# A change to a kernel

A Trainium2 kernel in raw Bass for eight cores. Each change is traced through the code before it is run; then its result is given, and at the end why.

## The inputs

From the reference program:

~~~python
kernel_name = 'mk_seq_postln_d1_jaxref_1024_0f7295'
~~~

The reference program's inputs, by name, type and shape, before any split over the cores:

~~~text
L0_attn_x: float32 [8, 4096, 1024]
L0_attn_Wq: float32 [1024, 1024]
L0_attn_bq: float32 [1024]
L0_attn_Wk: float32 [1024, 1024]
L0_attn_bk: float32 [1024]
L0_attn_Wv: float32 [1024, 1024]
L0_attn_bv: float32 [1024]
L0_attn_Wo: float32 [1024, 1024]
L0_attn_bo: float32 [1024]
L0_ffn_router_indices: int32 [2048, 2]
L0_ffn_routing_weights: float32 [2048, 8]
L0_ffn_gate_up_proj: float32 [8, 1024, 2048]
L0_ffn_gate_up_proj_bias: float32 [8, 2048]
L0_ffn_down_proj: float32 [8, 1024, 1024]
L0_ffn_down_proj_bias: float32 [8, 1024]
~~~

## The kernel

This version passes the check below. Parts that the changes do not touch are left out, as marked.

~~~python
import contextlib
import numpy as np
import ml_dtypes
import concourse.bass as bass
import concourse.mybir as mybir
from concourse.bass_utils import run_bass_kernel_spmd
F32 = mybir.dt.float32
BF16 = mybir.dt.bfloat16
I32 = mybir.dt.int32
AF = mybir.ActivationFunctionType
ALU = mybir.AluOpType
AX = mybir.AxisListType
# ... lines 13 to 18 left out
EPS = 1e-5
# ... lines 20 to 23 left out
class Unit:
    def __init__(self, kind, a=0, b=0, c=0, d=0):
        self.kind, self.a, self.b, self.c, self.d = kind, a, b, c, d
        self.u = self.i = self.slot = self.rope = -1
class Order:
    def __init__(self):
        self.steps = []
        self.slots = []
        self.begin = {}
# ... lines 33 to 39 left out
    def proj(self, n):
        if n < 16:
            out = [Unit("K", n)]
            if n % 4 == 3:
                out.append(Unit("Q2", n // 4))
        else:
            out = [Unit("K", n), Unit("Q", n)]
        return out + [Unit("V", n, 0), Unit("V", n, 1)]
    def s1_side(self, s):
        return [Unit("S1", s, p, qt, c) for p in range(2) for qt in range(2) for c in range(2 * qt + 2)]
    def s1_main(self, s):
        j = 7 - (s - 4) % 8
        return [Unit("S1", s, p, qt, c) for p in range(2) for qt in range(4) for c in range(j + 1)]
    def s1_chunk(self, s, c):
        return [Unit("S1", s, p, qt, c) for p in range(2) for qt in range(4)]
    def build(self):
# ... lines 56 to 62 stand in the diff
                j = 7 - (s - 4) % 8
                order = [4 * c + i for c in range(j - 1, -1, -1) for i in range(4)] + [4 * j + i for i in range(4)]
                kts = [order] * 4
            n = 4 * len(kts[0])
# ... lines 67 to 72 stand in the diff
                for kt in kts[h]:
                    self.steps.append((s, h, kt, kt == kts[h][0], kt == kts[h][-1]))
                    self.slots.append((len(self.steps) - 1, at[k]))
                    k += 1
            self.tend[s] = len(self.steps)
        def even(units, lo, hi):
# ... lines 79 to 85 stand in the diff
                pr = [x for n in range(4 * s + 4, 4 * s + 8) for x in self.proj(n)]
                placed += even(pr, 0, 0.7)
                placed += even(self.s1_side(s + 1), 0.75, 1.0)
                if s == 1:
                    placed += [(0.5, Unit("B"))]
            else:
                for n in range(16, 22):
                    f = (n - 16) / 6
# ... lines 94 to 106 stand in the diff
            placed = []
            if m + 9 < 32:
                placed += even(self.proj(16 + m + 9), 0, 0.6)
            if j > 0:
                placed += even(self.s1_main(s + 1), 0, 0.9)
            if g < 3:
                nxt = 4 + 8 * (g + 1)
                if j == 6:
                    placed += even(self.s1_chunk(nxt, 7) + self.s1_chunk(nxt, 6), 0.3, 0.95)
                elif j < 6:
                    placed += even(self.s1_chunk(nxt, j), 0.3, 0.95)
            if m == 0:
                placed += [(0.25, Unit("O", 3, 0)), (0.3, Unit("O", 3, 1))]
            if 1 <= m <= 24:
# ... lines 121 to 127 stand in the diff
        for qt in range(4):
            alone([Unit("O", 35, qt)])
            for _ in range(3):
                self.slots.append((None, []))
        for _ in range(6):
            self.slots.append((None, []))
    def number(self):
        self.units = []
        count = {}
        self.find = {}
        self.rope_at, self.late = {}, {}
        ropes = 0
        for k, (_, units) in enumerate(self.slots):
# ... lines 141 to 149 left out
        self.maxdone = {}
# ... lines 151 to 153 left out
        self.max_order = sorted(self.maxdone, key=lambda y: self.maxdone[y].u)
        self.max_count = {y: i + 1 for i, y in enumerate(self.max_order)}
def qbuf(s):
    return 3 if s >= 4 and (s - 4) % 8 == 0 else s % 3
def qturn(s):
    if qbuf(s) == 3:
        return (s - 4) // 8
    return sum(1 for x in range(s) if qbuf(x) == qbuf(s))
def mbuf(s):
    return 2 if s >= 4 and (s - 4) % 8 == 0 else s % 2
INPUTS = {
    "xT": ([8, 128, 4096], F32), "x": ([SEQ, D], F32),
    "x0T": ([4, 128, 4096], F32), "xqT": ([128, 2048], F32), "xq": ([NQ2, D], F32),
    "wk": ([4, 128, 2048], F32), "wq": ([4, 128, 2048], F32), "wv": ([4, 128, 2048], F32),
    "wo": ([128, 8192], F32),
    "bk": ([128, 8], F32), "bq": ([128, 8], F32), "bv": ([128, 8], F32), "bo": ([1, D], F32),
    "gu": ([NE, 8, 128, 2048], F32), "dn": ([NE, 4, 128, 2048], F32),
    "bgu": ([128, 128], F32), "dnb": ([NE, D], F32),
    "ridx": ([128, 4], I32), "rw": ([128, 16], F32),
# ... lines 173 to 179 stand in the diff
    nc = bass.Bass("TRN2", target_bir_lowering=False)
    es = contextlib.ExitStack()
    io = {n: nc.dram_tensor(n, shape, dt, kind="ExternalInput").ap() for n, (shape, dt) in INPUTS.items()}
    out_d = nc.dram_tensor("out", [SEQ, D], F32, kind="ExternalOutput").ap()
    outf_d = nc.dram_tensor("out_ffn", [NQ2, D], F32, kind="ExternalOutput").ap()
    def dram(name, shape, dt):
# ... lines 186 to 192 stand in the diff
    def sb(name, shape, dt):
        return es.enter_context(nc.sbuf_tensor(name, shape, dt))
    def sem(name):
        return es.enter_context(nc.semaphore(name))
    KP = sb("KP", [128, NSLOT * 4 * 512], BF16)
    VP = sb("VP", [128, NSLOT * 4 * 384], BF16)
    QP = sb("QP", [128, 4 * 4 * 512], BF16)
    XT = [sb(f"XT{i}", [128, 4096], BF16) for i in range(2)]
    WK = [sb(f"WK{i}", [128, 2048], BF16) for i in range(2)]
    WQ = [sb(f"WQ{i}", [128, 2048], BF16) for i in range(2)]
    WV = [sb(f"WV{i}", [128, 2048], BF16) for i in range(2)]
    TAB = [sb(f"TAB{i}", [128, 1536], BF16) for i in range(2)]
    TABQ = sb("TABQ", [128, 768], BF16)
    P = [sb(f"P{i}", [128, 512], BF16) for i in range(3)]
    EO = sb("EO", [128, 1024], BF16)
    T = sb("T", [128, 2048], BF16)
    ST = [sb(f"ST{i}", [128, 1024], BF16) for i in range(2)]
    CT = [sb(f"CT{i}", [128, 512], BF16) for i in range(2)]
    REC = sb("REC", [128, 512], F32)
    FW = sb("FW", [128, 8192], BF16)
    BIASB = sb("BIASB", [128, 1024], F32)
    XN = [sb(f"XN{i}", [128, 1024], F32) for i in range(3)]
    HB = sb("HB", [128, 4096], BF16)
    ACC = sb("ACC", [128, 2048], F32)
    FT = sb("FT", [128, 1024], BF16)
    SG = sb("SG", [128, 256], F32)
    MASKD = sb("MASKD", [128, 128], BF16)
    TRINEG = sb("TRINEG", [128, 128], BF16)
# ... lines 221 to 227 stand in the diff
    RIDX = sb("RIDX", [128, 4], I32)
    RW = sb("RW", [128, 16], F32)
# ... lines 230 to 236 stand in the diff
    G1, U1, GL = FT[:, 0:256], FT[:, 256:512], FT[:, 512:768]
    WO = FW[:, :].rearrange("p (k c) -> p k c", k=8)
    S2 = [es.enter_context(nc.psum_tensor(f"S2_{i}", [128, 512], F32)) for i in range(2)]
    CTX = [es.enter_context(nc.psum_tensor(f"CTX{i}", [128, 512], F32)) for i in range(2)]
    AUX = [es.enter_context(nc.psum_tensor(f"AUX{i}", [128, 1024], F32)) for i in range(2)]
    kp = KP[:, :].rearrange("p (s h c) -> p s h c", s=NSLOT, h=4)
# ... lines 243 to 251 stand in the diff
    s_wk = [sem(f"wk{i}") for i in range(2)]
# ... lines 253 to 266 stand in the diff
    s_os = [sem(f"os{i}") for i in range(3)]
    s_fw = [sem(f"fw{i}") for i in range(4)]
    s_h1d, s_h1t = sem("h1_st"), sem("h1_t")
    s_dnb = [sem(f"dnb{i}") for i in range(2)]
    s_of = sem("of_st")
    s_u, s_s2, s_pv = sem("unit"), sem("scores"), sem("ctx")
# ... lines 273 to 284 stand in the diff
    def last_unit_of_w(wi):
        return od.find[("V", 4 * wi + 3 if wi < 4 else 16 + 8 * (wi - 4) + 7, 1, 0, 0)]
    def sname(n):
        return 4 + n - 16
    def pe_bank(e, x):
# ... lines 290 to 292 left out
        if y.kind == "S1":
            e.wait_ge(s_mx, y.i + 1)
        elif y.kind in ("K", "Q", "Q2"):
            e.wait_ge(s_eo, 2 * y.rope + 2)
        elif y.kind == "V":
            e.wait_ge(s_va, 2 * y.i + 2)
        elif y.kind == "G":
            e.wait_ge(s_gu, 3 * y.i + 2)
        elif y.kind == "D":
# ... lines 302 to 309 stand in the diff
        aux = AUX[x.u % 2]
        pe_bank(e, x)
        if x.kind == "S1":
            s, p, qt, c = x.a, x.b, x.c, x.d
            n = od.kchunk(s, c)
            e.wait_ge(s_qp[qbuf(s)], 16 * (qturn(s) + 1))
# ... lines 316 to 318 left out
            masked = c >= 2 * qt if s < 4 else c == 7 - (s - 4) % 8
            if s < 4 and x.i == 0:
                e.wait_ge(s_mk, 16)
            for hh in range(2):
# ... lines 323 to 326 left out
                if masked and s < 4:
                    i = e.matmul(aux[:, 512 * hh:512 * (hh + 1)], IDENT[:, :],
                                 MASKS[:, 512 * (c - 2 * qt):512 * (c - 2 * qt + 1)], start=False, stop=True)
                elif masked:
                    i = e.matmul(aux[:, 512 * hh + cols - 128:512 * hh + cols], IDENT[:, :], MASKD[:, :],
                                 start=False, stop=True)
            i.then_inc(s_u, 1)
        elif x.kind in ("K", "Q", "Q2"):
            if x.kind == "Q2":
                wi, nq = x.a, 256
                e.wait_ge(s_xq, 16)
                src = XQ
                e.wait_ge(s_wq[wi % 2], 16 * (wi // 2 + 1))
                w = WQ[wi % 2]
# ... lines 341 to 347 stand in the diff
                    w = WK[wi % 2]
                else:
                    e.wait_ge(s_wq[wi % 2], 16 * (wi // 2 + 1))
                    w = WQ[wi % 2]
            for half in range(2):
                for k in range(8):
                    i = e.matmul(aux[:, 512 * half:512 * half + nq],
                                 w[:, 256 * k + 128 * half:256 * k + 128 * (half + 1)],
                                 src[:, nq * k:nq * (k + 1)], start=(k == 0), stop=(k == 7))
            i.then_inc(s_u, 1)
# ... lines 358 to 364 stand in the diff
                for k in range(8):
# ... lines 366 to 371 stand in the diff
            e.wait_ge(s_wo, 16)
            for half in range(2):
                for k in range(8):
                    i = e.matmul(aux[:, 512 * half:512 * (half + 1)], BVB[:, 128 * k:128 * (k + 1)],
                                 WO[:, k, 512 * half:512 * (half + 1)], start=(k == 0), stop=(k == 7))
            i.then_inc(s_u, 1)
        elif x.kind == "O":
            s, qt = x.a, x.b
            if s < 4:
                e.wait_ge(s_cx, 16)
                cx = CXS.rearrange("p (k c) -> p k c", k=8)
                e.wait_ge(s_wo, 16)
            else:
                e.wait_ge(s_cx, 16 * (s - 28 + 2))
                cx = HB[:, :].rearrange("p (k c) -> p k c", k=8)
# ... lines 387 to 391 left out
            i.then_inc(s_u, 1)
        elif x.kind == "G":
# ... lines 394 to 402 left out
            i.then_inc(s_u, 1)
        else:
# ... lines 405 to 408 left out
            for u in range(2):
                for k in range(8):
                    i = e.matmul(aux[:, 512 * u:512 * u + 256],
                                 INTT[:, 256 * k + 128 * u:256 * k + 128 * (u + 1)],
                                 w[:, 256 * k:256 * (k + 1)], start=(k == 0), stop=(k == 7))
            i.then_inc(s_u, 1)
# ... lines 415 to 418 left out
    def pe_scores(e, t):
        s, h, kt, first, last = od.steps[t]
        n = od.kchunk(s, kt // 4)
# ... lines 422 to 428 stand in the diff
        diag = s < 4 or kt >= 4 * (7 - (s - 4) % 8)
        i = e.matmul(S2[t % 2][:, c0:nq], kp[0:65, n % NSLOT, h, 128 * (kt % 4):128 * (kt % 4 + 1)],
                     qp[0:65, b, h, c0:nq], start=True, stop=not diag)
        if diag and s < 4:
            i = e.matmul(S2[t % 2][:, c0:c0 + 16], IDENT[:, :], SIDENEG[:, :], start=False, stop=True)
        elif diag:
            i = e.matmul(S2[t % 2][:, c0:c0 + 128], IDENT[:, :], TRINEG[:, :], start=False, stop=True)
        i.then_inc(s_s2, 1)
    def pe_ctx(e, t):
        s, h, kt, first, last = od.steps[t]
        n = od.kchunk(s, kt // 4)
        c0, nq = span(s, kt)
        b = 4 * s + h
        if first and b >= 2:
            e.wait_ge(s_norm, b - 1)
        e.wait_ge(s_va, 2 * (2 * n + kt % 4 // 2) + 2)
        e.wait_ge(s_exp, t + 1)
# ... lines 446 to 452 stand in the diff
                while ahead <= t:
                    pe_scores(e, ahead)
                    ahead += 1
                if k + 1 < len(od.slots) and od.slots[k + 1][0] is not None:
# ... lines 457 to 460 left out
            if t is not None:
                pe_ctx(e, t)
    LAG = 2
    rope_at, tail_at, dev_at, scale_at, out_at = {}, {}, {}, {}, {}
    for x in od.units:
# ... lines 466 to 476 stand in the diff
        s, p, qt, c = x.a, x.b, x.c, x.d
        aux = AUX[x.u % 2]
        e.wait_ge(s_u, x.u + 1)
        m = mbuf(s)
        cols = s1_cols(x)
        e.tensor_reduce(mx[:, m, 2 * p:2 * p + 2, qt, c],
                        aux[:, :].rearrange("p (b n) -> p b n", b=2)[:, :, 0:cols],
                        axis=AX.X, op=ALU.max).then_inc(s_mx, 1)
# ... lines 485 to 499 stand in the diff
        r = x.rope
        e.wait_ge(s_eo, 2 * r + 2)
        if x.kind == "Q2":
            nq = 256
            e.wait_ge(s_tabq, 16 * (x.a + 1))
            tab = TABQ
        else:
            nq = 512
# ... lines 508 to 519 left out
        e.tensor_tensor(T[:, 0:2 * nq], EO[:, 0:2 * nq], tab[:, 0:2 * nq], ALU.mult).then_inc(s_rope, 1)
        e.tensor_tensor(T[:, 2 * nq:4 * nq], EO[:, 0:2 * nq], tab[:, nq:3 * nq], ALU.mult).then_inc(s_rope, 1)
        e.wait_ge(s_rope, 3 * r + 2)
        t4 = T[:, 0:4 * nq].rearrange("p (a b c) -> p a b c", a=2, b=2)
        e.tensor_tensor(st[:, 0:2 * nq].rearrange("p (a c) -> p a c", a=2), t4[:, :, 0, :], t4[:, :, 1, :],
                        ALU.subtract).then_inc(s_rope, 1)
    def dve_norm(e, t):
        s, h, kt, first, last = od.steps[t]
# ... lines 528 to 539 stand in the diff
            e.wait_ge(s_cs[sk % 2][k % 2], 16 * (sk // 2 + 1))
        e.wait_ge(s_rec, b + 1)
        e.tensor_tensor(ct[lo:hi, 0:nq], CTX[b % 2][lo:hi, 0:nq], REC[lo:hi, 0:nq],
                        ALU.mult).then_inc(s_norm, 1)
    def dve_glu(e, x):
        aux = AUX[x.u % 2]
        e.wait_ge(s_u, x.u + 1)
# ... lines 547 to 549 left out
        e.tensor_scalar(G1, aux[:, 0:256], BGU[:, col:col + 1], 7.0, ALU.add, ALU.min).then_inc(s_gu, 1)
        e.tensor_scalar(U1, aux[:, 512:768], BGU[:, col + 8:col + 9], 7.0, ALU.add, ALU.min).then_inc(s_gu, 1)
# ... lines 552 to 564 stand in the diff
                               ALU.add, ALU.mult).then_inc(s_int, 1)
    def dve_down(e, x):
        aux = AUX[x.u % 2]
        e.wait_ge(s_u, x.u + 1)
# ... lines 569 to 571 left out
        elif x.i >= 4:
            e.wait_ge(s_da, 2 * x.i - 6)
        for u in range(2):
            a = ACC[:, 1024 * u + 256 * x.b:1024 * u + 256 * (x.b + 1)]
            e.scalar_tensor_tensor(a, aux[:, 512 * u:512 * u + 256], COEF[:, 16 + 8 * u + x.a:17 + 8 * u + x.a],
                                   a, ALU.mult, ALU.add).then_inc(s_da, 1)
# ... lines 578 to 586 left out
    def dve_out(e, x):
        o = x.i
        xn = XN[o % 3]
        e.wait_ge(s_u, x.u + 1)
        e.wait_ge(s_xb, o + 1)
        e.tensor_tensor(xn[:, :], AUX[x.u % 2][:, :], xn[:, :], ALU.add).then_inc(s_oh, 1)
# ... lines 593 to 596 left out
    def dve_scale(e, x):
# ... lines 598 to 601 left out
            e.tensor_tensor(st[:, 14:15], st[:, 14:15], st[:, 18:19], ALU.mult).then_inc(s_lr, 1)
            e.wait_ge(s_lr, lr0(o) + 1)
# ... lines 604 to 610 stand in the diff
            c = COEF[:, 16 + 8 * u:24 + 8 * u]
            e.tensor_scalar(COEF[:, 8 * u:8 * u + 8], IOTA[:, :], COEF[:, 48 + 2 * u:49 + 2 * u], None,
# ... lines 613 to 615 left out
        e.tensor_tensor(COEF[:, 0:16], COEF[:, 0:16], COEF[:, 16:32], ALU.add).then_inc(s_cf, 1)
        e.wait_ge(s_cf, 4)
        e.tensor_tensor(COEF[:, 16:32], COEF[:, 0:16], RW[:, :], ALU.mult).then_inc(s_cf, 1)
# ... lines 619 to 628 stand in the diff
                elif x.kind == "G":
                    dve_glu(e, x)
                elif x.kind == "D":
                    dve_down(e, x)
                elif x.kind == "O":
# ... lines 634 to 646 stand in the diff
                e.wait_ge(s_da, 64)
                for u in range(2):
                    dve_rows(e, ACC[:, 1024 * u:1024 * (u + 1)], STAT[:, 60 + 20 * u:80 + 20 * u], s_fl, 3 * u)
            if k == ffn_slot + 2:
                for u in range(2):
                    st = STAT[:, 60 + 20 * u:80 + 20 * u]
                    e.wait_ge(s_fa, 2 * u + 2)
                    e.scalar_tensor_tensor(st[:, 15:16], st[:, 12:13], -1.0, st[:, 14:15],
# ... lines 655 to 661 stand in the diff
            e.wait_ge(s_u, x.u + 1)
            if x.rope > 0:
                e.wait_ge(s_rope, 3 * x.rope - 1)
            for half in range(2):
                e.activation(EO[:, nq * half:nq * (half + 1)], aux[:, 512 * half:512 * half + nq], AF.Identity,
                             bias=BKQ[:, col + half:col + half + 1]).then_inc(s_eo, 1)
        elif x.kind == "V":
            n, half = x.a, x.b
            e.wait_ge(s_u, x.u + 1)
            if n >= NSLOT:
                e.wait_ge(s_pv, od.tend[od.last_user(n - NSLOT)])
            elif x.i == 0:
                e.wait_ge(s_one, 1)
            for kk in range(2):
# ... lines 676 to 681 stand in the diff
        n = la0(o)
        e.wait_ge(s_ln, 3 * o + 3)
        e.activation(st[:, 16:17], st[:, 13:14], AF.Ln, bias=EPSC[:, 0:1]).then_inc(s_la, 1)
        e.wait_ge(s_la, n + 1)
        if o >= 2:
            e.activation(st[:, 17:18], st[:, 16:17], AF.Exp, scale=-1.0).then_inc(s_la, 1)
        e.activation(st[:, 14:15], st[:, 16:17], AF.Exp, scale=-0.5).then_inc(s_la, 1)
        if o >= 2:
            e.wait_ge(s_la, n + 2)
            e.activation(st[:, 19:20], st[:, 17:18], AF.Ln, scale=-EPS, bias=EPSC[:, 1:2]).then_inc(s_la, 1)
            e.wait_ge(s_la, n + 4)
            e.activation(st[:, 18:19], st[:, 19:20], AF.Exp, scale=-0.5).then_inc(s_la, 1)
    def act_out(e, x):
# ... lines 695 to 700 left out
            dst = XN[o % 3][:, :]
        e.activation(dst, XN[o % 3][:, :], AF.Identity, bias=st[:, 15:16], scale=st[:, 14:15]).then_inc(s_on, 1)
# ... lines 703 to 713 stand in the diff
                c0, nq = span(s, kt)
                e.wait_ge(s_s2, t + 1)
                if t >= 3:
                    e.wait_ge(s_pv, t - 2)
# ... lines 718 to 728 stand in the diff
                act_dev(e, x)
            if k == ffn_slot + 1:
                for u in range(2):
                    st = STAT[:, 60 + 20 * u:80 + 20 * u]
                    e.wait_ge(s_fl, 3 * u + 3)
                    e.activation(st[:, 16:17], st[:, 13:14], AF.Ln, bias=EPSC[:, 0:1]).then_inc(s_fa, 1)
                    e.wait_ge(s_fa, 2 * u + 1)
                    e.activation(st[:, 14:15], st[:, 16:17], AF.Exp, scale=-0.5).then_inc(s_fa, 1)
            if k == ffn_slot + 3:
                for u in range(2):
# ... lines 739 to 741 left out
                    e.activation(a, a, AF.Identity, bias=st[:, 15:16], scale=st[:, 14:15]).then_inc(s_fo, 1)
# ... lines 743 to 745 left out
    def pool_weights(e, wi):
        g = wi % 4
        if wi >= 2:
            e.wait_ge(s_u, last_unit_of_w(wi - 2).u + 1)
        e.dma_start(WK[wi % 2][:, :], io["wk"][g]).then_inc(s_wk[wi % 2], 16)
        e.dma_start(WQ[wi % 2][:, :], io["wq"][g]).then_inc(s_wq[wi % 2], 16)
        e.dma_start(WV[wi % 2][:, :], io["wv"][g]).then_inc(s_wv[wi % 2], 16)
    def pool_bias(e, x):
# ... lines 754 to 757 left out
        e.tensor_tensor(XN[o % 3][:, :], XN[o % 3][:, :], BIASB[:, :], ALU.add).then_inc(s_xb, 1)
    def pool_piece(e, pc):
        ex, i = pc // 12, pc % 12
        if pc >= 4:
            q = pc - 4
            y = od.find[("G", q // 12, q % 12, 0, 0)] if q % 12 < 8 else od.find[("D", q // 12, q % 12 - 8, 0, 0)]
            e.wait_ge(s_u, y.u + 1)
        else:
            e.wait_ge(s_u, od.find[("O", 3, 1, 0, 0)].u + 1)
        src = io["gu"][ex, i] if i < 8 else io["dn"][ex, i - 8]
        e.dma_start(FW[:, 2048 * (pc % 4):2048 * (pc % 4 + 1)], src).then_inc(s_fw[pc % 4], 16)
    def pool_program(e):
# ... lines 770 to 782 stand in the diff
            xcast(i)
        todo = {}
        for wi in range(2, 8):
            todo.setdefault(last_unit_of_w(wi - 2).slot + 1, []).append(("w", wi))
        for x in od.units:
            if x.kind == "O":
                todo.setdefault(max(0, x.slot - 6, xn_slot(x)), []).append(("bias", x))
        side = od.find[("O", 3, 1, 0, 0)].slot
        todo.setdefault(side + 6, []).append(("h1", 0))
        for pc in range(96):
            q = pc - 4
            if q < 0:
                at = side + 7
            else:
                at = (od.find[("G", q // 12, q % 12, 0, 0)] if q % 12 < 8 else
# ... lines 798 to 800 left out
        for k in range(len(od.slots)):
            for what, x in todo.get(k, ()):
# ... lines 803 to 808 left out
                elif what == "wo":
                    e.wait_ge(s_u, last_d.u + 1)
                    e.dma_start(FW[:, :], io["wo"]).then_inc(s_wo, 16)
                else:
# ... lines 813 to 818 left out
                    for ex in range(NE):
                        row = XN[ex % 2]
                        e.wait_ge(s_dnb[ex % 2], 16 * (ex // 2 + 1))
                        for u in range(2):
# ... lines 823 to 825 left out
                            e.tensor_scalar(XN[2][:, :], row[:, :], COEF[:, 16 + 8 * u + ex:17 + 8 * u + ex], None,
                                            ALU.mult).then_inc(s_dt, 1)
                            e.wait_ge(s_dt, 2 * ex + u + 1)
                            e.tensor_tensor(a, XN[2][:, :], a, ALU.add).then_inc(s_dm, 1)
    def sp_x(e, n):
# ... lines 831 to 840 stand in the diff
        e.dma_start(TAB[n % 2][:, :], io["tab"][g, pos]).then_inc(s_tab[n % 2], 16)
    def sp_rope(e, x):
        r = x.rope
        st = ST[r % 2]
        if x.kind == "K":
            n = x.a
            e.wait_ge(s_rope, 3 * r + 3)
            if n >= NSLOT:
                e.wait_ge(s_pv, od.tend[od.last_user(n - NSLOT)])
            else:
                e.wait_ge(s_one, 1)
            for pr in range(2):
                for hh in range(2):
                    e.dma_start(kp[0:64, n % NSLOT, 2 * pr + hh, :],
                                st[64 * hh:64 * (hh + 1), 512 * pr:512 * (pr + 1)]).then_inc(s_kp[n % NSLOT], 16)
        else:
            s, nq = (x.a, 256) if x.kind == "Q2" else (sname(x.a), 512)
            e.wait_ge(s_rope, 3 * r + 3)
            for pr in range(2):
                for hh in range(2):
                    e.dma_start(q_d[s, 2 * pr + hh, 0:64, 0:nq],
                                st[64 * hh:64 * (hh + 1), nq * pr:nq * (pr + 1)]).then_inc(s_qst[s % 4], 16)
    def sp_q(e, s):
        b = qbuf(s)
        nq = 256 if s < 4 else 512
        e.wait_ge(s_qst[s % 4], 64 * (s // 4 + 1))
        e.wait_ge(s_zr, 16)
        old = [y for y in range(s) if qbuf(y) == b]
# ... lines 869 to 891 stand in the diff
        g = s if s < 4 else (s - 4) // 8
        kk = g + 4 * (h // 2)
        e.wait_ge(s_norm, b + 1)
# ... lines 895 to 898 left out
        nq = 256 if s < 4 else 512
        e.dma_start(dst, CT[b // 2 % 2][:, 0:nq]).then_inc(s_cs[s % 2][h // 2], 16)
    def sync_program(e):
        consts = (("maskd", MASKD), ("trineg", TRINEG), ("sideneg", SIDENEG), ("ident", IDENT),
                  ("bgu", BGU), ("bv", BV), ("ridx", RIDX), ("rw", RW), ("iota8", IOTA), ("epsc", EPSC))
        for nm, dst in consts:
# ... lines 905 to 913 stand in the diff
            todo.setdefault(max(0, k), []).append((what, x))
        for n in range(48):
            at(0 if n < 2 else od.find[("V", n - 2, 1, 0, 0)].slot + 3, "x", n)
        for x in od.ropes:
            at(x.slot + LAG + 1, "rope", x)
            if x.kind == "Q2":
                at(x.slot + LAG + 2, "q", x.a)
                if x.a < 3:
                    at(x.slot + LAG + 1, "tabq", x.a + 1)
            elif x.kind == "Q" and x.a == 16:
                at(x.slot + LAG + 3, "q", 4)
            elif x.kind == "Q" and x.a == 17:
                at(x.slot + LAG + 3, "q", 5)
        for s in range(6, 36):
            if qbuf(s) == 3:
# ... lines 929 to 947 stand in the diff
        at(side + 7, "h1t", 0)
        for ex in range(NE):
            at(side + 8 + 8 * ex, "dnb", ex)
        at(ffn_slot + 4, "of", 0)
        for k in range(len(od.slots) + 12):
            for what, x in todo.get(k, ()):
                if what == "x":
                    sp_x(e, x)
                elif what == "rope":
# ... lines 957 to 966 stand in the diff
                    e.wait_ge(s_rope, 3 * od.find[("Q2", x - 1, 0, 0, 0)].rope + 2)
                    e.dma_start(TABQ[:, :], io["tabq"][x]).then_inc(s_tabq, 16)
                elif what == "xn":
# ... lines 970 to 972 left out
                    elif o >= 2:
                        e.wait_ge(s_dm, 16)
                    src = io["xq"][128 * o:128 * (o + 1), :] if o < 2 else \
                        io["x"][512 * (7 - (x.a - 4) % 8) + 128 * x.b:512 * (7 - (x.a - 4) % 8) + 128 * (x.b + 1), :]
                    e.dma_start(XN[o % 3][:, :], src).then_inc(s_xn[o % 3], 16)
                elif what == "cxs":
# ... lines 979 to 984 left out
                elif what == "cx":
# ... lines 986 to 988 left out
                    if s > 28:
                        e.wait_ge(s_u, od.find[("O", s - 1, 3, 0, 0)].u + 1)
                    else:
                        e.wait_ge(s_u, last_d.u + 1)
# ... lines 993 to 999 left out
                elif what == "h1t":
                    e.wait_ge(s_h1d, 32)
                    e.wait_ge(s_u, od.find[("Q2", 3, 0, 0, 0)].u + 1)
# ... lines 1003 to 1005 left out
                elif what == "dnb":
# ... lines 1007 to 1010 left out
                    e.dma_start(XN[x % 2][:, :],
                                io["dnb"][x].partition_broadcast(128)).then_inc(s_dnb[x % 2], 16)
# ... lines 1013 to 1019 left out
    with nc.Block() as blk:
        @blk.tensor
        def _(e):
            tensor_program(e)
        @blk.vector
        def _(e):
            vector_program(e)
        @blk.scalar
        def _(e):
            scalar_program(e)
        @blk.gpsimd
        def _(e):
            pool_program(e)
        @blk.sync
        def _(e):
# ... lines 1035 to 1037 left out
def host_constants(c):
# ... lines 1039 to 1041 left out
    def tables(pos):
        ang = freq[:, None] * pos[None, :]
        cs, sn = np.cos(ang).astype(np.float32), np.sin(ang).astype(np.float32)
        return cs, sn
    cs, sn = tables(np.arange(SEQ, dtype=np.float64))
    cs, sn = (a.reshape(4, 128, 8, 512).transpose(0, 2, 1, 3) for a in (cs, sn))
    tab = np.concatenate([cs, sn, cs], axis=3).astype(bf)
    cq, sq = tables(8.0 * np.arange(NQ2) + c)
    cq, sq = cq.reshape(4, 128, NQ2), sq.reshape(4, 128, NQ2)
    tabq = np.concatenate([cq, sq, cq], axis=2).astype(bf)
    r = np.arange(128)
    maskd = np.where(r[None, :] <= r[:, None], 0.0, NEG)
    masks = np.where(np.arange(1024)[None, :] <= 8 * r[:, None] + c, 0.0, NEG)
    trineg = np.where(r[:, None] <= r[None, :], 0.0, NEG)
    sideneg = np.where(r[:, None] <= 8 * np.arange(16)[None, :] + c, 0.0, NEG)
# ... lines 1057 to 1063 stand in the diff
    n = x.shape[0] // 512
    return np.ascontiguousarray(x.reshape(n, 512, 8, 128).transpose(0, 3, 2, 1)).reshape(n, 128, 4096)
def by_group(w):
    n = w.shape[1] // 4
    return np.ascontiguousarray(w.reshape(8, 128, 4, n).transpose(2, 1, 0, 3)).reshape(4, 128, 8 * n)
def prep_inputs(L0_attn_x, L0_attn_Wq, L0_attn_bq, L0_attn_Wk, L0_attn_bk,
# ... lines 1070 to 1073 left out
    f32 = np.float32
    con = np.ascontiguousarray
    x = np.asarray(L0_attn_x, f32)
    Wq, Wk, Wv, Wo = (np.asarray(a, f32) for a in (L0_attn_Wq, L0_attn_Wk, L0_attn_Wv, L0_attn_Wo))
    bq, bk, bv, bo = (np.asarray(a, f32) for a in (L0_attn_bq, L0_attn_bk, L0_attn_bv, L0_attn_bo))
# ... lines 1079 to 1084 left out
        return by_group(np.concatenate([ev, odd], axis=2).reshape(D, 1024))
# ... lines 1086 to 1122 left out
~~~

## The check

Each version is built for the chip and then run in the instruction-level simulator with its race detector on. The run must end, and the outputs must be finite and agree with the reference within bounds. A version can fail by a data race, a semaphore race, a deadlock, NaN or inf, wrong values, a read of memory that it has not written, or a refusal by the build. The simulator fills memory that was never written with NaN and refuses most reads of bytes that still belong to an earlier tile. The race detector takes semaphore waits and drains, with what follows from them, as order. Queue order serves between TensorE's matmuls and transposes, except in the row-tile case below; on another engine it does not order a compute instruction's write after an earlier compute instruction's read, whatever the distance. It also counts as data races, when nothing orders them, two engines on one PSUM bank and 32-partition quadrant, reads included; two matmuls from different row tiles of one tiling mode into one bank and quadrant; and two Pool instructions in which different Q7 cores both read or both write the same 16 partitions, the cores being counted from each operand's start partition. A wait on an engine's compute instruction covers its earlier compute instructions. Most reads of SBUF or PSUM bytes last written under another tensor's name are refused, padding included.

## Change 1, to the kernel above

~~~diff
--- before.py
+++ after.py
@@ -56,7 +56,7 @@
         def alone(units):
             for x in units:
                 self.slots.append((None, [x]))
-        def block(s, placed):
+        def block(s, placed, nxt=None, own=True):
             if s < 4:
                 kts = [list(range(16))] * 4
             else:
@@ -67,6 +67,11 @@
             at = [[] for _ in range(n)]
             for share, x in sorted(placed, key=lambda y: y[0]):
                 at[min(n - 1, int(share * n))].append(x)
+            if own:
+                at[3].append(Unit("M", s, 1))
+            if nxt is not None:
+                last = max([i for i in range(n) for x in at[i] if (x.kind, x.a, x.b) == ("S1", nxt, 0)] + [0])
+                at[min(n - 2, last + 3)].append(Unit("M", nxt, 0))
             self.begin[s] = len(self.slots)
             k = 0
             for h in range(4):
@@ -79,7 +84,7 @@
             return [(lo + (hi - lo) * (i + 0.5) / len(units), x) for i, x in enumerate(units)]
         for n in range(4):
             alone(self.proj(n))
-        alone(self.s1_side(0))
+        alone(self.s1_side(0) + [Unit("M", 0, 0), Unit("M", 0, 1)])
         for s in range(4):
             placed = []
             if s < 3:
@@ -94,13 +99,13 @@
                     placed += even(self.proj(n), f, f + 1 / 6)
                     if n > 16:
                         placed += even(self.s1_chunk(4, 7 - (n - 17)), f, f + 1 / 6)
-            block(s, placed)
+            block(s, placed, s + 1 if s < 3 else None, s > 0)
         alone(self.proj(22))
         alone(self.s1_chunk(4, 2))
         alone(self.proj(23))
         alone(self.s1_chunk(4, 1))
         alone(self.proj(24))
-        alone(self.s1_chunk(4, 0))
+        alone(self.s1_chunk(4, 0) + [Unit("M", 4, 0), Unit("M", 4, 1)])
         pieces = [Unit("G", e, i) if i < 8 else Unit("D", e, i - 8) for e in range(NE) for i in range(12)]
         for m in range(32):
             s, g, j = 4 + m, m // 8, 7 - m % 8
@@ -121,7 +126,7 @@
                 placed += even(pieces[4 * (m - 1):4 * m], 0, 1)
             if m >= 25:
                 placed += even([Unit("O", s - 1, qt) for qt in range(4)], 0.2, 1.0)
-            block(s, placed)
+            block(s, placed, s + 1 if m < 31 else None, m > 0)
         self.begin[36] = len(self.slots)
         for _ in range(6):
             self.slots.append((None, []))
@@ -173,7 +178,7 @@
     "tab": ([4, 8, 128, 1536], BF16), "tabq": ([4, 128, 768], BF16),
     "maskd": ([128, 128], BF16), "masks": ([128, 1024], BF16),
     "trineg": ([128, 128], BF16), "sideneg": ([128, 16], BF16), "ident": ([128, 128], BF16),
-    "iota8": ([128, 8], F32), "epsc": ([128, 2], F32), "zrow": ([144, 512], BF16),
+    "iota8": ([128, 8], F32), "epsc": ([128, 3], F32), "zrow": ([144, 512], BF16),
 }
 def build_program():
     od = Order()
@@ -186,7 +191,6 @@
         return nc.dram_tensor(name, shape, dt, kind="Internal").ap()
     xbf_d = dram("xbf_d", [12, 128, 4096], BF16)
     q_d = dram("q_d", [36, 4, 65, 512], BF16)
-    m_d = dram("m_d", [36, 4, 512], BF16)
     ctx_d = dram("ctx_d", [8, 8, 128, 512], BF16)
     ctxs_d = dram("ctxs_d", [8, 128, 256], BF16)
     h1_d = dram("h1_d", [NQ2, D], BF16)
@@ -221,7 +225,7 @@
     SIDENEG = sb("SIDENEG", [128, 16], BF16)
     IDENT = sb("IDENT", [128, 128], BF16)
     MX = sb("MX", [128, 3 * 128], F32)
-    MROW = sb("MROW", [128, 3 * 16], BF16)
+    MZ = sb("MZ", [128, 2 * 8 * 65], BF16)
     BKQ = sb("BKQ", [128, 16], F32)
     BGU = sb("BGU", [128, 128], F32)
     BV = sb("BV", [128, 8], F32)
@@ -230,7 +234,7 @@
     IOTA = sb("IOTA", [128, 8], F32)
     COEF = sb("COEF", [128, 64], F32)
     STAT = sb("STAT", [128, 100], F32)
-    EPSC = sb("EPSC", [128, 2], F32)
+    EPSC = sb("EPSC", [128, 3], F32)
     XQ, H1T = HB[:, 0:2048], HB[:, 0:2048]
     BVB, INTT, CXS = HB[:, 2048:3072], HB[:, 2048:4096], HB[:, 2048:4096]
     MASKS = FT[:, :]
@@ -243,9 +247,10 @@
     vp = VP[:, :].rearrange("p (s k c) -> p s k c", s=NSLOT, k=4)
     qp = QP[:, :].rearrange("p (b h c) -> p b h c", b=4, h=4)
     mx = MX[:, :].rearrange("p (b h q c) -> p b h q c", b=3, h=4, q=4)
-    mrow = MROW[:, :].rearrange("p (b h q) -> p b h q", b=3, h=4)
+    mz = MZ[:, :].rearrange("p (b h q z) -> p b h q z", b=2, h=2, q=4)
+    mrow = mz[:, :, :, :, 64]
     VO = (0, 64, 192, 256)
-    s_c, s_mk = sem("consts"), sem("masks_side")
+    s_c, s_mk, s_bo = sem("consts"), sem("masks_side"), sem("bo_ld")
     s_zr = sem("zero_rows")
     s_xc = [sem(f"xcast{i}") for i in range(12)]
     s_xq = sem("xq_t")
@@ -253,14 +258,13 @@
     s_wq = [sem(f"wq{i}") for i in range(2)]
     s_wv = [sem(f"wv{i}") for i in range(2)]
     s_wo = sem("wo_ld")
+    s_xs = [sem(f"xt_first{i}") for i in range(2)]
     s_xt = [sem(f"xt{i}") for i in range(2)]
     s_tab = [sem(f"tab{i}") for i in range(2)]
     s_tabq = sem("tabq_ld")
     s_kp = [sem(f"kp{i}") for i in range(NSLOT)]
     s_qst = [sem(f"qst{i}") for i in range(4)]
     s_qp = [sem(f"qp{i}") for i in range(4)]
-    s_md = [sem(f"md{i}") for i in range(2)]
-    s_row = [[sem(f"row{i}_{p}") for p in range(2)] for i in range(4)]
     s_cs = [[sem(f"cs{i}_{p}") for p in range(2)] for i in range(2)]
     s_cx = sem("cx_ld")
     s_xn = [sem(f"xn{i}") for i in range(3)]
@@ -273,12 +277,16 @@
     s_one, s_bvb, s_bias = sem("ones"), sem("bvb"), sem("biasb")
     s_rope, s_mx, s_m = sem("rope"), sem("rowmax_part"), sem("rowmax")
     s_rec, s_norm = sem("recip"), sem("norm")
+    s_zero = sem("zero_strips")
     s_oh, s_ln, s_lr = sem("resid"), sem("ln"), sem("ln_scale")
     s_gu, s_gl, s_int, s_da = sem("gate_up"), sem("glu"), sem("inter"), sem("down_acc")
     s_cf, s_fl, s_fr = sem("coef"), sem("ffn_ln"), sem("ffn_scale")
     s_exp, s_eo, s_va, s_sg, s_on, s_fo = (sem("probs"), sem("eo"), sem("vals"), sem("exp_gate"), sem("out_n"),
                                            sem("ffn_n"))
     s_la, s_fa = sem("ln_exp"), sem("ffn_ln_exp")
+    s_row = sem("max_row")
+    s_lse = sem("ln_sum")
+    s_lg = sem("ln_gate")
     s_xb, s_dt, s_dm = sem("xbias"), sem("down_bias_part"), sem("down_bias")
     def wi_of(n):
         return n // 4 if n < 16 else 4 + (n - 16) // 8
@@ -302,8 +310,15 @@
             e.wait_ge(s_da, 2 * y.i + 2)
         elif y.kind == "O":
             e.wait_ge(s_oh, y.i + 1)
+        elif y.kind == "M":
+            e.wait_ge(s_row, y.i + 1)
         else:
             e.wait_ge(s_bias, 1)
+    def pe_x(e, n):
+        if n < 2:
+            e.wait_ge(s_xs[n], 16)
+        else:
+            e.wait_ge(s_xt[n % 2], 16 * (n // 2))
     def s1_cols(x):
         return 128 * (x.c + 1) if x.a >= 4 and x.d == 7 - (x.a - 4) % 8 else 512
     def pe_unit(e, x):
@@ -341,7 +356,7 @@
             else:
                 n, nq = x.a, 512
                 wi = wi_of(n)
-                e.wait_ge(s_xt[n % 2], 16 * (n // 2 + 1))
+                pe_x(e, n)
                 src = XT[n % 2][:, :]
                 if x.kind == "K":
                     e.wait_ge(s_wk[wi % 2], 16 * (wi // 2 + 1))
@@ -358,7 +373,7 @@
         elif x.kind == "V":
             n, half = x.a, x.b
             wi = wi_of(n)
-            e.wait_ge(s_xt[n % 2], 16 * (n // 2 + 1))
+            pe_x(e, n)
             e.wait_ge(s_wv[wi % 2], 16 * (wi // 2 + 1))
             for kk in range(2):
                 t0 = 128 * (2 * half + kk)
@@ -366,6 +381,15 @@
                     i = e.matmul(aux[:, 512 * kk:512 * kk + 256],
                                  XT[n % 2][:, 512 * k + t0:512 * k + t0 + 128],
                                  WV[wi % 2][:, 256 * k:256 * (k + 1)], start=(k == 0), stop=(k == 7))
+            i.then_inc(s_u, 1)
+        elif x.kind == "M":
+            s, p = x.a, x.b
+            e.wait_ge(s_m, od.max_count[(s, p)])
+            e.wait_ge(s_zero, 1)
+            for hh in range(2):
+                for qt in range(2 if s < 4 else 4):
+                    i = e.matmul(aux[0:65, 512 * hh + 128 * qt:512 * hh + 128 * (qt + 1)],
+                                 mz[:, od.max_count[(s, p)] % 2, hh, qt, :], IDENT[:, :], start=True, stop=True)
             i.then_inc(s_u, 1)
         elif x.kind == "B":
             e.wait_ge(s_bvb, 1)
@@ -422,7 +446,7 @@
         c0, nq = span(s, kt)
         b = qbuf(s)
         if first:
-            e.wait_ge(s_row[b][h // 2], 16 * (qturn(s) + 1))
+            e.wait_ge(s_row, od.find[("M", s, h // 2, 0, 0)].i + 1)
         e.wait_ge(s_kp[n % NSLOT], 64 * (n // NSLOT + 1))
         if t >= 2:
             e.wait_ge(s_exp, t - 1)
@@ -446,7 +470,7 @@
         e.matmul(CTX[b % 2][:, c0:nq], vp[:, n % NSLOT, kt % 4, VO[h]:VO[h] + 128],
                  P[t % 3][:, c0:nq], start=first, stop=last).then_inc(s_pv, 1)
     def tensor_program(e):
-        e.wait_ge(s_c, 16 * 13)
+        e.wait_ge(s_c, 16 * 12)
         ahead = 0
         for k, (t, units) in enumerate(od.slots):
             if t is not None:
@@ -466,11 +490,15 @@
         if x.rope >= 0:
             rope_at.setdefault(x.slot + LAG, []).append(x)
         if x.kind == "G":
-            tail_at.setdefault(x.slot + LAG, []).append(x)
+            tail_at.setdefault(x.slot + 4, []).append(x)
         if x.kind == "O":
             dev_at.setdefault(x.slot + 1, []).append(x)
             scale_at.setdefault(x.slot + 2, []).append(x)
             out_at.setdefault(x.slot + 3, []).append(x)
+    norm_at = {}
+    for k, (t, _) in enumerate(od.slots):
+        if t is not None and od.steps[t][4]:
+            norm_at[k + 3] = [t]
     last_d = od.units[max(x.u for x in od.units if x.kind == "D")]
     ffn_slot = last_d.slot + LAG
     def dve_max(e, x):
@@ -485,15 +513,17 @@
         if od.maxdone[(s, p)] is x:
             e.wait_ge(s_mx, x.i + 1)
             k = od.max_count[(s, p)]
-            old = [od.max_count[y] for y in od.max_order[:k - 1] if mbuf(y[0]) == m and y[1] == p]
-            if old:
-                e.wait_ge(s_md[old[-1] % 2], 32 * ((old[-1] + 1) // 2))
+            if k > 2:
+                old = od.max_order[k - 3]
+                e.wait_ge(s_u, od.find[("M", old[0], old[1], 0, 0)].u + 1)
+            elif k == 1:
+                e.wait_ge(s_zero, 1)
             if s < 4:
                 for u in range(2):
-                    i = e.tensor_reduce(mrow[:, m, 2 * p:2 * p + 2, u], mx[:, m, 2 * p:2 * p + 2, u, 0:2 * u + 2],
+                    i = e.tensor_reduce(mrow[:, k % 2, :, u], mx[:, m, 2 * p:2 * p + 2, u, 0:2 * u + 2],
                                         axis=AX.X, op=ALU.max)
             else:
-                i = e.tensor_reduce(mrow[:, m, 2 * p:2 * p + 2, :],
+                i = e.tensor_reduce(mrow[:, k % 2, :, :],
                                     mx[:, m, 2 * p:2 * p + 2, :, 0:8 - (s - 4) % 8], axis=AX.X, op=ALU.max)
             i.then_inc(s_m, 1)
     def dve_rope(e, x):
@@ -528,12 +558,7 @@
         b = 4 * s + h
         nq = 256 if s < 4 else 512
         lo, hi = (0, 64) if h % 2 == 0 else (64, 128)
-        sl, sh = (64, 128) if h % 2 == 0 else (0, 64)
         ct = CT[b // 2 % 2]
-        e.wait_ge(s_pv, t + 1)
-        if b >= 2:
-            e.wait_ge(s_norm, b - 1)
-        e.reciprocal(REC[lo:hi, 0:nq], CTX[b % 2][sl:sh, 0:nq]).then_inc(s_rec, 1)
         if b >= 4:
             k = b // 2 - 2
             sk = k // 2
@@ -552,13 +577,9 @@
         e.wait_ge(s_gu, 3 * x.i + 2)
         e.tensor_scalar(U1, U1, -7.0, None, ALU.max).then_inc(s_gu, 1)
     def dve_glu_tail(e, x):
-        e.wait_ge(s_sg, x.i + 1)
-        e.tensor_scalar(SG[:, :], SG[:, :], 1.0, None, ALU.add).then_inc(s_gl, 1)
-        e.wait_ge(s_gl, 3 * x.i + 1)
-        e.reciprocal(SG[:, :], SG[:, :]).then_inc(s_gl, 1)
-        e.wait_ge(s_gl, 3 * x.i + 2)
+        e.wait_ge(s_sg, 2 * x.i + 2)
         e.tensor_tensor(GL, SG[:, :], G1, ALU.mult).then_inc(s_gl, 1)
-        e.wait_ge(s_gl, 3 * x.i + 3)
+        e.wait_ge(s_gl, x.i + 1)
         if x.b == 0 and x.a > 0:
             e.wait_ge(s_u, od.find[("D", x.a - 1, 3, 0, 0)].u + 1)
         e.scalar_tensor_tensor(INTT[:, 256 * x.b:256 * (x.b + 1)], U1, 1.0, GL,
@@ -604,7 +625,7 @@
         e.scalar_tensor_tensor(st[:, 15:16], st[:, 12:13], -1.0, st[:, 14:15],
                                ALU.mult, ALU.mult).then_inc(s_lr, 1)
     def dve_coef(e):
-        e.wait_ge(s_c, 16 * 13)
+        e.wait_ge(s_c, 16 * 12)
         e.tensor_copy(COEF[:, 48:52], RIDX[:, :]).then_inc(s_cf, 1)
         e.wait_ge(s_cf, 1)
         for u in range(2):
@@ -619,10 +640,15 @@
     def vector_program(e):
         e.memset(KP[64:65, :], -1.0)
         e.memset(VP[:, :].rearrange("p (k x) -> p k x", x=192)[:, :, 64:128], 1.0).then_inc(s_one, 1)
+        e.memset(mz[:, :, :, :, 0:64], 0.0).then_inc(s_zero, 1)
         dve_coef(e)
         e.tensor_copy(BVB.rearrange("p (k c) -> p k c", k=8),
                       BV[:, :].unsqueeze(2).to_broadcast([128, 8, 128])).then_inc(s_bvb, 1)
         for k, (t, units) in enumerate(od.slots):
+            for x in tail_at.get(k, ()):
+                dve_glu_tail(e, x)
+            for x in norm_at.get(k, ()):
+                dve_norm(e, x)
             for x in units:
                 if x.kind == "S1":
                     dve_max(e, x)
@@ -634,13 +660,10 @@
                     dve_out(e, x)
                 elif x.kind == "B":
                     e.wait_ge(s_u, x.u + 1)
+                    e.wait_ge(s_bo, 16)
                     e.tensor_tensor(BIASB[:, :], AUX[x.u % 2][:, :], BIASB[:, :], ALU.add).then_inc(s_bias, 1)
             for x in rope_at.get(k, ()):
                 dve_rope(e, x)
-            for x in tail_at.get(k, ()):
-                dve_glu_tail(e, x)
-            if t is not None and od.steps[t][4]:
-                dve_norm(e, t)
             for x in scale_at.get(k, ()):
                 dve_scale(e, x)
             if k == ffn_slot:
@@ -655,7 +678,13 @@
                                            ALU.mult, ALU.mult).then_inc(s_fr, 1)
     def act_unit(e, x):
         aux = AUX[x.u % 2]
-        if x.rope >= 0:
+        if x.kind == "M":
+            s, p = x.a, x.b
+            nq = 256 if s < 4 else 512
+            e.wait_ge(s_u, x.u + 1)
+            e.activation(qp[64:65, qbuf(s), 2 * p:2 * p + 2, 0:nq],
+                         aux[64:65, :].rearrange("p (h c) -> p h c", h=2)[:, :, 0:nq], AF.Copy).then_inc(s_row, 1)
+        elif x.rope >= 0:
             nq = 256 if x.kind == "Q2" else 512
             g = x.a if x.kind == "Q2" else wi_of(x.a) % 4
             col = (0 if x.kind == "K" else 8) + 2 * g
@@ -676,6 +705,20 @@
                 dst = vp[:, n % NSLOT, 2 * half + kk, :].rearrange("p (g t c) -> p g t c", g=2, c=64)[:, :, 0:3:2, :]
                 e.activation(dst, aux[:, 512 * kk:512 * kk + 256].rearrange("p (g t c) -> p g t c", g=2, c=64),
                              AF.Copy).then_inc(s_va, 1)
+    def act_recip(e, t, part):
+        s, h = od.steps[t][0:2]
+        b = 4 * s + h
+        nq = 256 if s < 4 else 512
+        lo, hi = (0, 64) if h % 2 == 0 else (64, 128)
+        sl, sh = (64, 128) if h % 2 == 0 else (0, 64)
+        if part == 0:
+            e.wait_ge(s_pv, t + 1)
+            if b >= 2:
+                e.wait_ge(s_norm, b - 1)
+            e.activation(REC[lo:hi, 0:nq], CTX[b % 2][sl:sh, 0:nq], AF.Ln).then_inc(s_lse, 1)
+        else:
+            e.wait_ge(s_lse, b + 1)
+            e.activation(REC[lo:hi, 0:nq], REC[lo:hi, 0:nq], AF.Exp, scale=-1.0).then_inc(s_rec, 1)
     def act_dev(e, x):
         o = x.i
         st = STAT[:, 20 * (o % 3):20 * (o % 3) + 20]
@@ -703,11 +746,12 @@
     def scalar_program(e):
         e.add_instruction(mybir.InstLoadActFuncSet(
             name=e.bass.get_next_instruction_name(), act_func_set_id=LNEXP_SET, ins=[], outs=[]))
-        e.wait_ge(s_c, 16 * 13)
+        e.wait_ge(s_c, 16 * 12)
         glu = {}
         for x in od.units:
             if x.kind == "G":
-                glu.setdefault(x.slot + 1, []).append(x)
+                for i in range(3):
+                    glu.setdefault(x.slot + 1 + i, []).append((i, x))
         for k, (t, units) in enumerate(od.slots):
             if t is not None:
                 s, h, kt, first, last = od.steps[t]
@@ -718,11 +762,22 @@
                 e.activation(P[t % 3][:, c0:nq], S2[t % 2][:, c0:nq], AF.Exp, scale=0.125).then_inc(s_exp, 1)
             for x in units:
                 act_unit(e, x)
-            for x in glu.get(k, ()):
-                e.wait_ge(s_gu, 3 * x.i + 1)
-                if x.i > 0:
-                    e.wait_ge(s_gl, 3 * x.i)
-                e.activation(SG[:, :], G1, AF.Exp, scale=-1.702).then_inc(s_sg, 1)
+            for x in norm_at.get(k + 2, ()):
+                act_recip(e, x, 0)
+            for x in norm_at.get(k + 1, ()):
+                act_recip(e, x, 1)
+            for part, x in glu.get(k, ()):
+                if part == 0:
+                    e.wait_ge(s_gu, 3 * x.i + 1)
+                    if x.i > 0:
+                        e.wait_ge(s_gl, x.i)
+                    e.activation(SG[:, :], G1, AF.Exp, scale=-1.702).then_inc(s_sg, 1)
+                elif part == 1:
+                    e.wait_ge(s_sg, 2 * x.i + 1)
+                    e.activation(SG[:, :], SG[:, :], AF.Ln, bias=EPSC[:, 2:3]).then_inc(s_lg, 1)
+                else:
+                    e.wait_ge(s_lg, x.i + 1)
+                    e.activation(SG[:, :], SG[:, :], AF.Exp, scale=-1.0).then_inc(s_sg, 1)
             for x in out_at.get(k, ()):
                 act_out(e, x)
             for x in dev_at.get(k, ()):
@@ -770,13 +825,15 @@
         def xcast(i):
             e.dma_start(xbf_d[i], io["x0T"][i] if i < 4 else io["xT"][11 - i]).then_inc(s_xc[i], 16)
         e.dma_start(WK[0][:, :], io["wk"][0]).then_inc(s_wk[0], 16)
-        xcast(0)
+        e.dma_start(XT[0][:, :], io["x0T"][0]).then_inc(s_xs[0], 16)
         e.dma_start(WV[0][:, :], io["wv"][0]).then_inc(s_wv[0], 16)
-        xcast(1)
+        e.dma_start(XT[1][:, :], io["x0T"][1]).then_inc(s_xs[1], 16)
+        xcast(2)
+        xcast(3)
         e.dma_start(WQ[0][:, :], io["wq"][0]).then_inc(s_wq[0], 16)
         e.dma_start(XQ, io["xqT"]).then_inc(s_xq, 16)
-        xcast(2)
-        xcast(3)
+        xcast(0)
+        xcast(1)
         pool_weights(e, 1)
         e.dma_start(FW[:, :], io["wo"]).then_inc(s_wo, 16)
         for i in range(4, 12):
@@ -831,10 +888,10 @@
         ci = n % 4 if n < 16 else 4 + (n - 16) % 8
         g = wi_of(n) % 4
         pos = n % 4 if n < 16 else 7 - (n - 16) % 8
-        e.wait_ge(s_xc[ci], 16)
         if n >= 2:
+            e.wait_ge(s_xc[ci], 16)
             e.wait_ge(s_u, od.find[("V", n - 2, 1, 0, 0)].u + 1)
-        e.dma_start(XT[n % 2][:, :], xbf_d[ci]).then_inc(s_xt[n % 2], 16)
+            e.dma_start(XT[n % 2][:, :], xbf_d[ci]).then_inc(s_xt[n % 2], 16)
         if n >= 2:
             y = od.find[("K", n - 2, 0, 0, 0)] if n - 2 < 16 else od.find[("Q", n - 2, 0, 0, 0)]
             e.wait_ge(s_rope, 3 * y.rope + 2)
@@ -869,23 +926,6 @@
         if old:
             e.wait_ge(s_pv, od.tend[old[-1]])
         e.dma_start(qp[0:65, b, :, 0:nq], q_d[s, :, :, 0:nq].rearrange("h p c -> p h c")).then_inc(s_qp[b], 16)
-    def sp_m(e, y):
-        s, p = y
-        k = od.max_count[y]
-        nq = 256 if s < 4 else 512
-        e.wait_ge(s_m, k)
-        for h in (2 * p, 2 * p + 1):
-            e.dma_start(m_d[s, h, 0:nq].rearrange("(q r) -> r q", r=128), mrow[:, mbuf(s), h, 0:nq // 128],
-                        allow_slow_non_contiguous=True).then_inc(s_md[k % 2], 16)
-    def sp_row(e, y):
-        s, p = y
-        k = od.max_count[y]
-        nq = 256 if s < 4 else 512
-        b = qbuf(s)
-        e.wait_ge(s_md[k % 2], 32 * ((k + 1) // 2))
-        e.wait_ge(s_qp[b], 16 * (qturn(s) + 1))
-        e.dma_start(qp[64:65, b, 2 * p:2 * p + 2, 0:nq],
-                    m_d[s:s + 1, 2 * p:2 * p + 2, 0:nq]).then_inc(s_row[b][p], 16)
     def sp_ctx(e, t):
         s, h, kt, first, last = od.steps[t]
         b = 4 * s + h
@@ -905,9 +945,9 @@
             e.dma_start(dst[:, :], io[nm]).then_inc(s_c, 16)
         e.dma_start(BKQ[:, 0:8], io["bk"]).then_inc(s_c, 16)
         e.dma_start(BKQ[:, 8:16], io["bq"]).then_inc(s_c, 16)
-        e.dma_start(BIASB[:, :], io["bo"][0].partition_broadcast(128)).then_inc(s_c, 16)
         e.dma_start(TABQ[:, :], io["tabq"][0]).then_inc(s_tabq, 16)
         e.dma_start(MASKS, io["masks"]).then_inc(s_mk, 16)
+        e.dma_start(BIASB[:, :], io["bo"][0].partition_broadcast(128)).then_inc(s_bo, 16)
         e.dma_start(q_d[:, :, 64, :].rearrange("s h c -> (s h) c"), io["zrow"]).then_inc(s_zr, 16)
         todo = {}
         def at(k, what, x):
@@ -929,19 +969,16 @@
                 at(od.begin[s - 7] + 1, "q", s)
             else:
                 at(od.begin[s - 1] + 1, "q", s)
-        for y in od.max_order:
-            at(od.maxdone[y].slot + 1, "m", y)
-            at(od.maxdone[y].slot + 3, "row", y)
         for k, (t, units) in enumerate(od.slots):
             if t is not None and od.steps[t][4] and od.steps[t][1] % 2 == 1:
-                at(k + 1, "ctx", t)
+                at(k + 4, "ctx", t)
         for x in od.units:
             if x.kind == "O":
                 at(xn_slot(x), "xn", x)
                 if x.a < 4 and x.b == 0:
                     at(x.slot - 10, "cxs", x)
                 elif x.b == 0:
-                    at(max(x.slot - 4, od.begin[x.a + 1] + 1), "cx", x)
+                    at(max(x.slot - 4, od.begin[x.a + 1] + 4), "cx", x)
                 if x.a >= 4:
                     at(x.slot + 4, "st", x)
         side = od.find[("O", 3, 1, 0, 0)].slot
@@ -957,10 +994,6 @@
                     sp_rope(e, x)
                 elif what == "q":
                     sp_q(e, x)
-                elif what == "m":
-                    sp_m(e, x)
-                elif what == "row":
-                    sp_row(e, x)
                 elif what == "ctx":
                     sp_ctx(e, x)
                 elif what == "tabq":
@@ -1057,7 +1090,7 @@
     return {
         "tab": tab, "tabq": tabq, "maskd": maskd.astype(bf), "masks": masks.astype(bf),
         "trineg": trineg.astype(bf), "sideneg": sideneg.astype(bf), "ident": np.eye(128).astype(bf),
-        "epsc": np.tile(np.array([EPS, 1.0 + EPS], np.float32), (128, 1)),
+        "epsc": np.tile(np.array([EPS, 1.0 + EPS, 1.0], np.float32), (128, 1)),
         "iota8": np.tile(np.arange(8, dtype=np.float32), (128, 1)), "zrow": np.zeros((144, 512), bf),
     }
 def chunks_t(x):
~~~

### Trace

1. Hunks in order.
- `block` takes `nxt` and `own`, and adds "M" units: M(s,1) at index 3 of its block, M(nxt,0) three slots after the last S1(nxt,0). M(0,·) and M(4,·) stand alone.
- `epsc` gains a column. `m_d`, MROW, `s_md` and `s_row[b][p]` go. MZ `[128,1040]` BF16, `s_bo`, `s_xs`, `s_zero`, `s_row`, `s_lse` and `s_lg` arrive.
- PE: `pe_x`, unit M into AUX, `s_row` in `pe_scores`, `s_c` 13 to 12.
- DVE: the maxima go to MZ, the reciprocals leave, the GLU tail moves to slot+4 and the norm to k+3, both ahead of the units.
- ACT: row copy into `qp[64:65]`, Ln/Exp reciprocal, three-part gate.
- Pool: XT[0] and XT[1] are loaded directly. SP: `sp_m` and `sp_row` go, `bo` gets its own semaphore, ctx moves to k+4 and cx to begin+4.

2. Are all M operands legal? `aux[0:65, ...]` is written with `mz[:, k%2, hh, qt, :]` ([128,65]) stationary and IDENT ([128,128]) moving, both BF16 in SBUF. Row 64 becomes the transposed maximum column. Columns 512*hh+128*qt..+128 stay in one bank each. Every matmul has `start=True` on disjoint columns and nothing accumulates, so the bit clearing over the bank that the Trainium skill's PSUM page describes does no harm. ACT reads partition 64 of PSUM and writes SBUF partition 64. The view `(h c)` with 0:nq matches: 256 columns for qt 0,1 when s<4, 512 otherwise.

3. Who writes MZ before PE reads it? Strips 0:64 come from the memset with `s_zero`, which PE waits on. Column 64 comes from the reduce with `s_m`, and PE waits `max_count`. For s<4 only u=0,1 are written and PE reads only `range(2)`. No unwritten byte is read.

4. Can MZ slot k%2 be overwritten early? The slot relies on M being issued in `max_order`. Block s=0: n=64, S1(1,0) shares run to 0.75+0.25*5.5/12=0.865, slot 55; M(1,0) goes to 58; S1(1,1) occupies 56 to 63. M(1,1) is at slot 3 of block 1. Orders agree. Block s=11 (j=0, n=16): M(11,1) at 3, S1(12,0) ends at slot 9, M(12,0) at 12, S1(12,1) ends at 14. Order again agrees. `e.wait_ge(s_u, od.find[("M", old[0], old[1], 0, 0)].u + 1)` with `old = od.max_order[k - 3]` is the rank k-2 user, the same slot. For (12,1) that user is M(11,1) at slot 3, before slot 14, so no cycle forms. Rank 2 has no predecessor.

5. Does the ACT write to `qp[64:65]` race with the `sp_q` load of rows 0:65, now that the removed `sp_row` wait on `s_qp` is gone? S1 waits `s_qp[qbuf(s)]`, its DVE maximum waits `s_u`, M waits `s_m`, ACT waits `s_u` of M. The load is therefore finished. S1(s,0) reads of heads 0,1 are also complete at M(s,0); S1(s,1) touches heads 2,3. The next load into that buffer waits `s_pv` at `tend[old]`, after scores that waited `s_row`. Ordered both ways.

6. Is `s_row` reached before the scores need it? The first score of block s+1 is at earliest issued in slot n-1 of block s, and M(nxt,0) is capped at n-2. Head 2 of the shortest block starts at slot 8, with its score no earlier than slot 7, and M(s,1) sits at 3. The count `.i + 1` follows unit order, which ACT follows. PE's M at slot 3 needs DVE's maximum from the previous block's last slots and, through `pe_bank`, the reader of the unit two back. No cycle.

7. AUX reuse after M: `pe_bank` waits `s_row` for y of kind M, so ACT's read precedes the next write of that pair of banks. The inserted units shift `x.u % 2`, but every consumer uses x.u itself.

8. Reciprocal. t ends at slot k; Ln at k+1, Exp at k+2, norm at k+3. Ln waits `s_pv` t+1, and `s_norm` b-1 for REC's earlier readers of that half. Exp waits `s_lse` b+1, norm waits `s_rec` b+1. PE's refill of CTX[b%2] waits `s_norm`. With four-slot heads, b+2 starts at k+5, past k+3. DVE and ACT on one CTX bank are separated by `s_rec`. The sums are positive, so Ln is finite.

9. GLU. Part 0 of unit i waits `s_gl` ≥ i; a tail now increments once, so this matches. `s_sg` counts 2 per unit: part 1 waits 2i+1, the tail 2i+2, part 2 waits `s_lg` i+1. For n=16 the pieces stand at 2, 6, 10, 14; the tail of the one at 2 runs at the start of slot 6, before `dve_glu` rewrites G1. Lines 547 to 549 hold that unit's guard and are left out; no printed line shows a stale count there. D's `s_int` wait is in lines left out, but the last G's tail lands no later than D's slot and before its units.

10. First chunks. `pe_x` for n=0,1 waits `s_xs[n]` 16; n=2 waits `s_xt[0]` 16, n=3 `s_xt[1]` 16, n=47 16*23. SP increments only for n>=2, so the counts fit. The XT casts go through gpsimd, where the Trainium skill's DMA page places casts. SP's overwrite waits V(n-2), which follows the direct load. xcast(0) and (1) still precede n=4's wait.

11. `s_c`: ten constants plus bk and bq give 12. BIASB's add waits `s_bo`. EPSC's third column is 1.0 on the host and in the shape [128,3].

12. SP. ctx at k+4 waits a norm issued at k+3. cx at begin+4 follows ctx at begin+3. O(34,0) in block 35 is at share 0.3, slot 4; PE waits there, while the norm at begin+2 needs only earlier PE work. O(35,0) is at begin+6, later still.

13. Space: MZ adds 2080 bytes against 96 removed. The printed tensors except KP and VP total about 140460 bytes; NSLOT is left out at 7168 bytes each, so the total cannot be formed. Ten slots would make 212140, under about 212,800, by roughly 0.7 KiB before any padding. Semaphores fall by three on balance.

14. MX reuse: S1's write waits `s_u`, whose PE unit waited for a later DVE or ACT consumer two units back, well past the final reduce.

15. Weighing: no fault stands. The riskiest new access is ACT's write to `qp[64:65]`, closed by `e.wait_ge(s_m, od.max_count[(s, p)])` behind S1's `s_qp` wait. What remains is unseen lines (547 to 549, numbering of units) and the space total. The forecast is a pass.

Verdict before the run: it passes the check (chance of passing: 81 in 100).

### Result

The version deadlocked.

~~~text
DeadlockException: Deadlock detected!
simulate(): machine quiescent with 5 timeline(s) still parked — deadlock:
  Core 0: ACT waits for DVE, DVE waits for ACT.
  Core 0: ACT is stuck at I-37013 (EventSemaphore, just before kernel.py:695): rope (Sem175) is 96 and must be >= 98. DVE I-31431 (TensorTensor, kernel.py:550) would add 1, but comes 6 instructions after I-31425, where DVE is stuck; 155 more instructions would add to it.
  Core 0: DVE is stuck at I-31425 (EventSemaphore, just before kernel.py:567): recip (Sem178) is 15 and must be >= 16. ACT I-37017 (Activation, kernel.py:721) would add 1, but comes 4 instructions after I-37013, where ACT is stuck; 128 more instructions would add to it.
  Core 0: PL is stuck at I-45969 (EventSemaphore, just before kernel.py:805): unit (Sem169) is 176 and must be >= 189. PE I-4068 (Matmult, kernel.py:381) would add 1, but comes 18 instructions after I-4050, where PE is stuck; 1406 more instructions would add to it.
  Core 0: PE is stuck at I-4050 (EventSemaphore, just before kernel.py:381): eo (Sem192) is 66 and must be >= 68. ACT I-37014 (Activation, kernel.py:695) would add 1, but comes 1 instruction after I-37013, where ACT is stuck; 101 more instructions would add to it.
  Core 0: SP is stuck at I-46669 (EventSemaphore, just before kernel.py:911): rope (Sem175) is 96 and must be >= 99. DVE I-31431 (TensorTensor, kernel.py:550) would add 1, but comes 6 instructions after I-31425, where DVE is stuck; 155 more instructions would add to it.
~~~

## Trying a fix

ACT and DVE wait for each other. Block 3 ends at slot T with b=15; then K22 (rope 32) stands at T+1 and Q22 (rope 33) at T+2. ACT runs units first: Q22 needs `rope` 3*33-1 = 98. Rope 32 is run by DVE at T+3, where the change put `dve_norm` ahead of it, and that norm needs `recip` 16. The Exp that gives it is ACT's `act_recip(e, x, 1)` at T+2, behind Q22. PE, PL and SP only follow. The repair can put that Exp ahead of the units; its one wait is on `s_lse`, from slot T+1. The norm keeps its place. The GLU tail has the same shape, but needs ropes in adjacent slots, and the printed placement puts none beside a G.

~~~diff
--- before.py
+++ after.py
@@ -761,10 +761,10 @@
                     e.wait_ge(s_pv, t - 2)
                 e.activation(P[t % 3][:, c0:nq], S2[t % 2][:, c0:nq], AF.Exp, scale=0.125).then_inc(s_exp, 1)
+            for x in norm_at.get(k + 1, ()):
+                act_recip(e, x, 1)
             for x in units:
                 act_unit(e, x)
             for x in norm_at.get(k + 2, ()):
                 act_recip(e, x, 0)
-            for x in norm_at.get(k + 1, ()):
-                act_recip(e, x, 1)
             for part, x in glu.get(k, ()):
                 if part == 0:
~~~

The Exp at T+2 now precedes any unit there. A unit in slot c waits at most for DVE's slot c+1, whose norm waits on ACT only for the Exp at the head of ACT's slot c, so that cycle cannot form in any block. No count, buffer or byte total changes, and REC keeps its `s_lse`, `s_rec` and `s_norm` waits. What remains is a later fault that the deadlock hid, likely around left-out guards of the GLU or the final blocks. Chance of passing: 83 in 100.

The patched version passed the check.

The run confirms that with the Exp of `act_recip` ahead of slot T+2's units the program ends without a deadlock or race; the patched version was not run on a chip. The patch cures the fault and keeps the change. It gives up only issuing that slot's units before the Exp. The GLU gate's last Exp still stands behind `act_unit(e, x)`, safe only while no ropes sit in adjacent slots just after a G.

## Why change 1 failed

The deciding rule: an engine takes its instructions in order, so one behind an unmet wait never issues. The Trainium skill's PSUM page calls the ScalarE and VectorE queues strict FIFO, so a chip would hang too.

Before the change DVE computed the reciprocal itself in the head's last slot, after that slot's rope work. Its `s_pv` wait reached ACT through the probabilities' Exp, which ACT issues before that slot's units. A rope unit in an earlier ACT slot needed only rope work that stood ahead of the norm on DVE.

The trace in hindsight. Step 8 fell short: "Ln at k+1, Exp at k+2, norm at k+3" gives the placement rightly, but the step took a lower slot number as an order between engines. The position inside ACT's slot, after `act_unit`, was never examined, nor was that unit's `e.wait_ge(s_rope, 3 * x.rope - 1)`. No step visited a norm next to two adjacent rope units, although `alone(self.proj(22))` gives exactly that.

The hunk moving `dve_norm` ahead of `dve_rope` was listed in step 1, but step 8 tested only its CTX and REC hazards. Step 12 went wrong: "the norm at begin+2 needs only earlier PE work" overlooks that norm's `e.wait_ge(s_rec, b + 1)`, which after the change ACT has to meet. Step 15's "no fault stands" is false as well; the lines that decide the deadlock are all printed.

Steps 4 and 6 closed their own cycles correctly, but the claims did not cover this one. Step 14 is an argument by distance, not a quoted chain of waits; no message contradicts it.

To carry over. When work moves from one in-order engine to another and its result is consumed some slots later, follow, for each slot around the handoff, every wait ahead of the producer on its queue, and check that none needs, directly or through another engine, the consumer or an instruction behind it. Include places where units with their own cross-engine waits sit in adjacent slots after a block ends.
